# Cross-attention with layer norms and a top-two mixture of experts

A Trainium2 kernel in raw Bass, and a series of changes to it. Each change is traced through the code, then its result is given.

The kernel is written per engine: sync, tensor, scalar, vector and gpsimd each walk one common list of stages built by `stage_order` and run the stages that they own. Chunks of four batch items pass through a layer norm, the projections, scores, softmax, an output projection with residual, a second norm and a router, and token rows are then scattered to expert areas in `xs` for blocked expert matmuls. Several matmul operands are split into a rounded high part and a low remainder in float32r. Buffers such as `x1`, `zz` and `xr` rotate over two or three slots, and PSUM banks rotate through `bank` and `freed`. Named semaphores, waited on through `Waiter`, order the engines and guard each reuse of a slot.

## The inputs

The reference program's inputs, by name, type and shape:

~~~text
x: float32 [64, 128, 128]
ctx_768: float32 [64, 77, 96]
L0_xattn_q_w: float32 [128, 128]
L0_xattn_q_b: float32 [128]
L0_xattn_kv_w: float32 [96, 256]
L0_xattn_kv_b: float32 [256]
L0_xattn_proj_w: float32 [128, 128]
L0_xattn_proj_b: float32 [128]
L0_ffn_gamma: float32 [128]
L0_ffn_beta: float32 [128]
L0_ffn_router_w: float32 [8, 128]
L0_ffn_W1: float32 [8, 128, 512]
L0_ffn_W2: float32 [8, 512, 128]
~~~

## The kernel

This version passes the check below. Parts that the changes do not touch are left out, as marked.

~~~python
from contextlib import ExitStack
import concourse.bass as bass
from concourse import mybir
F = mybir.dt.float32
R = mybir.dt.float32r
U32 = mybir.dt.uint32
ALU = mybir.AluOpType
ACT = mybir.ActivationFunctionType
AX = mybir.AxisListType
NB, S, D = 64, 128, 128
CS, CD = 77, 96
H, HD = 16, 8
E, FF = 8, 512
BLK = 512
NBLK = (2 * NB * S + E * (BLK - 1)) // BLK
AREA = NB * S + BLK
K1 = 16
NYO = 8
ROW = 144
NC = NB // 4
NP = NB // 2
TC = 4 * S
KC = 4 * CS
SCALE = float(HD) ** -0.5
EPS = 1e-5
TEMP = 1.5
N_LDV, N_CV = 16, 21
ONE_EPS, EPS_EPS = 1.0 + EPS, EPS * EPS
PERIOD = 10.0
PAIR = dict(KD=-6.694, SC00=-1.342, SC01=0.953, SC10=2.794, SC11=4.894, MT=6.843, ND=7.500, ST00=10.494, EX00=10.544, ST01=12.046,
            EX01=12.714, ST10=13.726, EX10=13.776, ST11=15.168, EX11=15.954, PV=18.892, OE=19.384, OT=21.259, ON=24.460, PR=26.246)
CHUNK = dict(LX=-71.094, A0=-37.125, CT=-36.320, A1=-32.605, A2=-32.555, XH=-32.008, XP=-30.446, XT=-28.842, QP=-22.040, KP=-21.275,
             QL=-20.108, KL=-18.952, KG0=-14.102, QG0=-12.582, QG1=-12.010, KG1=-11.559, KG2=-11.147, KG3=-10.803, QG2=-7.132,
             QG3=-4.471, VP=3.685, B0=36.892, B1=37.204, B2=40.072, B3=40.122, XR=45.536, XS=47.646, ZT=48.719, RT=50.779,
             LT=50.829, LS=50.879, LE=50.929, TP0=51.516, TP1=54.578, TP2=54.628, TP3=54.678, TP4=54.728, TP5=54.778, TP6=54.828,
             TP7=56.287, TP8=58.612, TP9=59.378, TP10=60.094, TP11=61.382, TP12=61.726, RK=64.779, TP13=64.943, TP14=65.280,
             TP15=66.502, TP16=66.552)
SCATTER, SCATTER_GAP, LAYER = 66.0, 2.0, 0.8
class Sems:
    def __init__(self, nc, ctx):
        self.nc, self.ctx, self.made = nc, ctx, {}
    def __getitem__(self, name):
        if name not in self.made:
            self.made[name] = self.ctx.enter_context(self.nc.semaphore("s_" + name))
        return self.made[name]
class Waiter:
    def __init__(self, eng, sems):
        self.eng, self.sems, self.met = eng, sems, {}
    def wait_ge(self, name, value):
        if value > self.met.get(name, 0):
            self.met[name] = value
            self.eng.wait_ge(self.sems[name], value)
def stage_order():
    def named(name, n):
        stem = name.rstrip("0123456789")
        digits = name[len(stem):]
        if stem in ("SC", "ST", "EX"):
            return (stem, n, int(digits[0]), int(digits[1]))
        return (name, n) if stem in ("A", "B") else (stem, n, int(digits)) if digits else (name, n)
    timed = [(PERIOD * p + t, named(name, p)) for p in range(NP) for name, t in PAIR.items()]
    timed += [(2 * PERIOD * c + t, named(name, c)) for c in range(NC) for name, t in CHUNK.items()]
    end = PERIOD * (NP - 1) + PAIR["PR"]
    for c in range(NC):
        t = 2 * PERIOD * c
        if t + SCATTER <= end:
            timed += [(t + SCATTER + SCATTER_GAP * j, ("SW", c, j)) for j in range(8)]
        if c in COUNTED:
            i = COUNTED.index(c)
            steps = ([("PD",)] if c == NC - 1 else []) + [("TN", i, j) for j in range(3)]
            k = {2: 1, 3: 2}.get(i)
            if k:
                steps += [("TA", k, j) for j in range(13)] + [None] * 2 + [("TM", k), ("TE", k)] + [("TA", k, j) for j in range(13, 18) if k == 1]
            timed += [(t + CHUNK["TP13"] + 0.3 + 0.5 * j, step) for j, step in enumerate(steps) if step]
    for e_ in range(E):
        timed.append((30.0 * e_ + 10, ("WL", e_)))
        timed += [(30.0 * e_ + 25 + 10 * k, ("WS", e_, k)) for k in range(2)]
    timed.sort(key=lambda it: it[0])
    out = [step for t, step in timed if t <= end]
    late = [it for it in timed if it[0] > end]
    scatters = [("SW", c, j) for c in range(NC) for j in range(8) if 2 * PERIOD * c + SCATTER > end]
    loads = [step for t, step in late if step[0] == "SW"]
# ... lines 82 to 102 left out
COUNTED = (7, 10, 11, 15)
BANKED = ("XT", "QP", "CT", "KP", "QG", "KG", "VP", "MT", "OT", "ON", "PR", "ZT", "RT", "RK", "TM")
# ... lines 105 to 114 left out
NX = 6
LAG = 3
SHARED = 10
FIRST_SUM = 29
# ... lines 119 to 158 left out
def xattn_moe(nc, x, ctx_in, wa_in, kvw_in, wb_in, W1, W2, sel, cst, tok, spare, out):
    st = ExitStack()
    with st:
        sems = Sems(nc, st)
        def tile(ctx, name, shape, dt=F, n=1):
            ts = [ctx.enter_context(nc.sbuf_tensor(f"{name}_{i}" if n > 1 else name, shape, dt)) for i in range(n)]
            return ts[0] if n == 1 else ts
        xs = nc.dram_tensor("xs", (E * AREA + (E - 1) * BLK, ROW), F, kind="Internal").ap()
        wsd = nc.dram_tensor("wsd", (E, 4, 128, 512), F, kind="Internal").ap()
        ys = nc.dram_tensor("ys", (2 * NB * S + (2 * E - 1) * BLK, D), F, kind="Internal").ap()
        res = nc.dram_tensor("res", (NB, S, D), F, kind="Internal").ap()
# ... lines 170 to 242 left out
        P = tile(sa, "P", [CS, 4, 4, S], F, 4)
# ... lines 244 to 269 left out
        pt = lambda name, n: [st.enter_context(nc.psum_tensor(f"{name}{i}", [128, 512], F)) for i in range(n)]
        pm, po = pt("pm", 3), pt("po", 1)[0]
        pT = st.enter_context(nc.psum_tensor("pt", [128, 2, 512], F))
        ps = st.enter_context(nc.psum_tensor("ps", [128, 2, 512], F))
# ... lines 274 to 287 left out
        def bank(*step):
            s, n = uses[step]
            return pm[s], f"pm{s}", n
        def freed(*step):
            s, n = uses[step]
            return f"pm{s}", n + 1
# ... lines 294 to 297 left out
        def _(eng):
            w = Waiter(eng, sems)
            def load(dst, src, name):
                eng.dma_start(dst, src).then_inc(sems[name], 16)
            def x_load(c):
                load(xin[c % NX][:, :, :], x[4 * c:4 * c + 4].rearrange("b n d -> n b d"), f"lx{c % NX}")
            def c_load(c):
                load(cin[c % 3][:, :, :], ctx_in[4 * c:4 * c + 4].rearrange("b m d -> m b d"), f"lc{c % 3}")
# ... lines 306 to 328 left out
            def ND(p):
                c, i = p // 2, 2 * (p % 2)
                w.wait_ge(*freed("MT", p))
                load(qc[c % 2][24:128:32, i:i + 2, :, :].rearrange("p i g n -> p (i g) n").bitcast(F),
                     nm[p % 2][:, :].bitcast(F), f"nm{p % 2}")
            def XS(c):
                w.wait_ge("xr", 4 * c + 4)
                load(res[4 * c:4 * c + 4].rearrange("b n d -> n b d"), xr[c % 2][:, :, :], f"sx{c % 2}")
                if c == 0:
                    load(xs[E * AREA:, :].rearrange("(p q) w -> p (q w)", q=4), spare[BLK:, :].rearrange("(p q) w -> p (q w)", q=4), "pads")
            def WL(e_):
                s = e_ % 2
                w.wait_ge("wlo", 2 * (e_ - 1))
                load(wr[s][:, 0, :], W1[e_], f"wr{s}")
                load(wr[s][:, 1, :].rearrange("p (k d) -> p k d", k=4), W2v[e_], f"wr{s}")
            def WS(e_, k):
                if k:
                    w.wait_ge("wlo", 2 * e_ + 2)
                    load(wsd[e_].rearrange("a p w -> p a w"), ws[:, :, :].bitcast(F), "wst")
            def many(src, lo, hi, top):
                return list(nc.values_load_multi_w_load_instructions(src[0:1, lo:hi], engines=[mybir.EngineType.SP], min_val=0,
                                                                     max_val=top)[1])
            def PD():
                w.wait_ge("padi", 1)
                for at in many(padi, 0, E, E * AREA - BLK):
                    load(xs[bass.ds(at, BLK), :].rearrange("(p q) w -> p (q w)", p=128),
                         spare[0:BLK, :].rearrange("(p q) w -> p (q w)", p=128), "pads")
# ... lines 356 to 371 left out
            def BW1(u):
                w.wait_ge("wst", 16 * E)
                w.wait_ge("wlo", 2 * E)
                w.wait_ge("M1", 4 * (u - 2))
                if u == 1:
                    w.wait_ge(*freed("PR", NP - 1))
                load(w1[u % 3].bitcast(F), wsd[bass.ds(at_exp[u], 1), 0:2].rearrange("e a p w -> p (e a) w"), f"w1{u % 3}")
            def BW2(u):
                w.wait_ge("M2", 4 * (u - 2))
                load(w2[u % 3].bitcast(F), wsd[bass.ds(at_exp[u], 1), 2:4].rearrange("e a p w -> p (e a) w"), f"w2{u % 3}")
            def RL(c):
                w.wait_ge(*freed("PR", NP - 1))
                w.wait_ge(f"sx{c % 2}", 16 * (c // 2 + 1))
                load(rr[:, c, :], lines(rows_res, c), "rr")
# ... lines 386 to 405 left out
            for k in range(4):
                w.wait_ge(f"so{k}", 16 * (NC // 4))
        @block.tensor
        def _(eng):
            w = Waiter(eng, sems)
            def three(dst, wh, wl, xh_, xl, name):
                eng.matmul(dst, wl, xh_, start=True, stop=False)
                eng.matmul(dst, wh, xh_, start=False, stop=False)
                eng.matmul(dst, wh, xl, start=False, stop=True).then_inc(sems[name], 1)
            def XT(c):
                w.wait_ge("ld_a", 16)
                w.wait_ge("xh", 4 * c + 4)
# ... lines 418 to 421 left out
                ins.then_inc(sems["xT"], 1)
            def QP(c):
                w.wait_ge(*freed("XT", c))
                t, s, n = bank("QP", c)
                w.wait_ge(s, n)
                eng.matmul(t[:, :], qwf[:, :], xTf[:, :], start=True, stop=True).then_inc(sems["q"], 1)
            def CT(c):
                w.wait_ge("ld_a", 16)
                w.wait_ge(f"lc{c % 3}", 16 * (c // 3 + 1))
                t, s, n = bank("CT", c)
                w.wait_ge(s, n)
                for i in range(4):
                    ins = eng.transpose(t[0:CD, i * CS:(i + 1) * CS], cin[c % 3][:, i, :], idf[0:CS, 0:CS])
                ins.then_inc(sems["cT"], 1)
            def KP(c):
                w.wait_ge("ld_kv", 16)
                w.wait_ge(*freed("CT", c))
                t, s, n = bank("KP", c)
                w.wait_ge(s, n)
                eng.matmul(t[:, 0:KC], kwf[:, :], cf[c % 2][:, :], start=True, stop=True).then_inc(sems["k"], 1)
            def QG(c, g):
                w.wait_ge("c_sel", 4)
                w.wait_ge(*freed("QP", c))
                t, s, n = bank("QG", c, g)
                w.wait_ge(s, n)
                eng.matmul(t[:, :], selr[:, g, :], qh[:, :], start=True, stop=False)
                eng.matmul(t[:, :], selr[:, 4 + g, :], ql[:, :], start=False, stop=True).then_inc(sems["qc"], 1)
            def KG(c, g):
                w.wait_ge("c_sel", 2)
                w.wait_ge(*freed("KP", c))
                t, s, n = bank("KG", c, g)
                w.wait_ge(s, n)
                eng.matmul(t[:, 0:KC], selr[:, 8 + g, :], kh[:, :], start=True, stop=False)
                eng.matmul(t[:, 0:KC], selr[:, 12 + g, :], kl[:, :], start=False, stop=True).then_inc(sems["kc"], 1)
            def VP(c):
                w.wait_ge("ld_kv", 16)
                w.wait_ge(*freed("CT", c))
                t, s, n = bank("VP", c)
                w.wait_ge(s, n)
                for i in range(4):
                    ins = eng.matmul(t[0:CS, i * 128:(i + 1) * 128], cf[c % 2][:, i * CS:(i + 1) * CS], vwf[:, :],
                                     start=True, stop=True)
                ins.then_inc(sems["v"], 1)
            def SC(p, i, h):
# ... lines 466 to 472 left out
                ins.then_inc(sems["S"], 1)
            def MT(p):
                w.wait_ge("mx", 4 * p + 4)
                t, s, n = bank("MT", p)
                w.wait_ge(s, n)
                eng.transpose(t[0:32, 0:128], mx[p % 2][:, :], idf[:, :]).then_inc(sems["mT"], 1)
            def ST(p, i, h):
# ... lines 480 to 487 left out
                ins.then_inc(sems["T"], 1)
            def PV(p):
                c = p // 2
                w.wait_ge(*freed("VP", c))
                w.wait_ge("c_v", N_CV)
                w.wait_ge("p", 4 * p + 4)
# ... lines 494 to 499 left out
                ins.then_inc(sems["Og"], 1)
            def OT(p):
                w.wait_ge("osb", p + 1)
                t, s, n = bank("OT", p)
                w.wait_ge(s, n)
                for g in range(4):
                    ins = eng.transpose(t[:, g * 128:(g + 1) * 128], osb[p % 2][:, g, :], idf[:, :])
                ins.then_inc(sems["oX"], 1)
            def ON(p):
                w.wait_ge(*freed("OT", p))
                t, s, n = bank("ON", p)
                w.wait_ge(s, n)
                for i in range(2):
                    ins = eng.transpose(t[:, i * 128:(i + 1) * 128], on[p % 2][:, i, :], idf[:, :])
                ins.then_inc(sems["onT"], 1)
# ... lines 515 to 522 left out
            def ZT(c):
                w.wait_ge("zz", 4 * c + 4)
                t, s, n = bank("ZT", c)
                w.wait_ge(s, n)
                for i in range(4):
                    ins = eng.transpose(t[:, i * 128:(i + 1) * 128], zz[c % 2][:, i, 0:128], idf[:, :])
                ins.then_inc(sems["zT"], 1)
            def RT(c):
                w.wait_ge(*freed("ZT", c))
                t, s, n = bank("RT", c)
                w.wait_ge(s, n)
                for i in range(4):
                    ins = eng.matmul(t[:, i * 8:(i + 1) * 8], xn[c % 2][:, i * 128:(i + 1) * 128], rwf[:, :], start=True, stop=True)
                ins.then_inc(sems["rt"], 1)
# ... lines 537 to 548 left out
            def TM(k):
                w.wait_ge("ta", 13 if k == 1 else 31)
                t, s, n = bank("TM", k)
                w.wait_ge(s, n)
                m = 10 * (K1 if k == 1 else NBLK - K1)
                eng.matmul(t[:, 0:m], ones[:, :], flat(diag)[:, 0:m], start=True, stop=True).then_inc(sems["tm"], 1)
# ... lines 555 to 562 left out
            def M1(u, f):
                k = 4 * u + f
                w.wait_ge(f"w1{u % 3}", 16 * (u // 3 + 1))
                w.wait_ge("gl", u + 1)
                w.wait_ge("sh", k - 3)
                fs = slice(f * 128, (f + 1) * 128)
                three(hid[k % 4], w1[u % 3][:, 0, fs], w1[u % 3][:, 1, fs], gh[u % 2][:, :], gl[u % 2][:, :], "M1")
# ... lines 570 to 601 left out
        def _(eng):
            w = Waiter(eng, sems)
            def sel_copy(g):
                w.wait_ge(f"ld_sel{g}", 16)
                eng.copy(selr[:, (4 * g + 8) % 16:(4 * g + 8) % 16 + 4, :], stg[g][:, :, :]).then_inc(sems["c_sel"], 1)
            def XT(c):
                t, s, _ = bank("XT", c)
                w.wait_ge("xT", c + 1)
                w.wait_ge("q", c)
                eng.copy(xTf[:, :], t[:, :]).then_inc(sems[s], 1)
            def QP(c):
                t, _, _ = bank("QP", c)
                w.wait_ge("ld_a", 16)
                w.wait_ge("q", c + 1)
                w.wait_ge("qc", 4 * c)
                eng.activation(qh[:, :], t[:, :], ACT.Identity, bias=cols[:, 0:1]).then_inc(sems["qh"], 1)
            def CT(c):
                t, s, _ = bank("CT", c)
                w.wait_ge("cT", c + 1)
                if c >= 2:
                    w.wait_ge("v", c - 1)
                eng.copy(cf[c % 2][:, :], t[0:CD, 0:KC]).then_inc(sems[s], 1)
            def KP(c):
                t, _, _ = bank("KP", c)
                w.wait_ge("ld_a", 16)
                w.wait_ge("k", c + 1)
                w.wait_ge("kc", 4 * c)
                eng.activation(kh[:, :], t[:, 0:KC], ACT.Identity, bias=cols[:, 1:2]).then_inc(sems["kh"], 1)
            def QG(c, g):
                t, s, _ = bank("QG", c, g)
                w.wait_ge("qc", 4 * c + g + 1)
                if c >= 2:
                    w.wait_ge("T", 8 * (c - 1))
                eng.copy(qc[c % 2][:, :, g, :], t[:, :].rearrange("p (i n) -> p i n", i=4)).then_inc(sems[s], 1)
            def KG(c, g):
                t, s, _ = bank("KG", c, g)
                w.wait_ge("kc", 4 * c + g + 1)
                if c >= 2:
                    w.wait_ge("T", 8 * (c - 1))
                eng.activation(kc[c % 2][:, :, g, :], t[:, 0:KC].rearrange("p (i n) -> p i n", i=4), ACT.Identity,
                               bias=cols[:, 4:5]).then_inc(sems[s], 1)
            def MT(p):
                t, s, _ = bank("MT", p)
                w.wait_ge("mT", p + 1)
                if p >= 2:
                    w.wait_ge(f"nm{p % 2}", 16 * (p // 2))
                eng.copy(nm[p % 2][:, :], t[0:32, 0:128]).then_inc(sems[s], 1)
            def EX(p, i, h):
                w.wait_ge("T", 4 * p + 2 * i + h + 1)
                w.wait_ge("Og", p - 1)
                two = slice(2 * h, 2 * h + 2)
                eng.activation(P[(2 * p + i) % 4][:, two, :, :], pT[0:CS, :, :].rearrange("m j (g n) -> m j g n", g=4), ACT.Exp,
                               scale=SCALE).then_inc(sems["p"], 1)
            def OE(p):
                w.wait_ge("Og", p + 1)
                w.wait_ge("oX", p - 1)
                w.wait_ge("c_v", N_CV)
                eng.copy(osb[p % 2][:, :, :], po[:, :]).then_inc(sems["osb"], 1)
            def ON(p):
                t, s, _ = bank("ON", p)
                w.wait_ge("onT", p + 1)
                w.wait_ge("pr", p - 1)
                eng.copy(oT[p % 2][:, :, :], t[:, 0:256].rearrange("p (i d) -> p i d", i=2)).then_inc(sems[s], 1)
            def ZT(c):
                t, s, _ = bank("ZT", c)
                w.wait_ge("zT", c + 1)
                w.wait_ge("rt", c - 1)
                eng.activation(xn[c % 2][:, :], t[:, :], ACT.Identity, bias=cols[:, 3:4],
                               scale=cols[:, 2:3]).then_inc(sems[s], 1)
            def LE(c):
                w.wait_ge(*freed("RT", c))
                eng.activation(sm[c % 2][:, 1, :, :], sm[c % 2][:, 0, :, :], ACT.Exp, scale=1.0 / TEMP).then_inc(sems["r2"], 1)
            def WS(e_, k):
                s = e_ % 2
                w.wait_ge(f"wr{s}", 32 * (e_ // 2 + 1))
                w.wait_ge("wst", 16 * e_)
                eng.copy(ws[:, 2 * k, :], wr[s][:, k, :]).then_inc(sems["whi"], 1)
            def BT(u):
                w.wait_ge(*freed("PR", NP - 1))
                w.wait_ge("bT", u + 1)
                w.wait_ge("gl", u - 1)
                eng.activation(xnb[u % 2][:, :], pm[1][:, :], ACT.Identity, bias=cols[:, 3:4], scale=cols[:, 2:3]).then_inc(sems["xnb"], 1)
# ... lines 684 to 689 left out
                w.wait_ge("M2", k - 5)
                eng.activation(sh[k % 6][:, :], t, ACT.Silu).then_inc(sems["sh"], 1)
            def YC(u):
                if SHARED <= u < FIRST_SUM:
                    return
                w.wait_ge("yT", u)
                w.wait_ge("M2", 4 * u + 4)
                w.wait_ge("yX", u - 1)
                eng.copy(yT[u % 2][:, :], (pm[0], po)[u % 2][:, :]).then_inc(sems["yT"], 1)
            def YS(c):
                w.wait_ge("yr", c + 1)
                eng.dma_start(lines(rows_out, c), y0[c % 4][:, :]).then_inc(sems[f"so{c % 4}"], 16)
            for g in range(4):
                sel_copy(g)
            stages = {"XT": XT, "QP": QP, "CT": CT, "KP": KP, "QG": QG, "KG": KG, "MT": MT, "EX": EX, "OE": OE, "ON": ON,
                      "ZT": ZT, "LE": LE, "WS": WS, "BT": BT, "M1": M1, "YC": YC, "YS": YS}
            for name, *at in order:
                if name in stages:
                    stages[name](*at)
        @block.vector
        def _(eng):
            w = Waiter(eng, sems)
            def stats(c, k, src, *i4):
                if c >= 1:
                    w.wait_ge(f"mv{k}", 4 * c)
                for i in i4:
                    eng.bn_stats(bst[:, k, i, :], src[:, i, :]).then_inc(sems[f"bst{k}"], 1)
            def aggr(c, k):
                w.wait_ge(f"bst{k}", 4 * c + 4)
                if c >= 2:
                    w.wait_ge(f"rs{k}", c - 1)
                    w.wait_ge(f"nm_{k}", c - 1)
                for i in range(4):
                    eng.bn_aggr(mv[c % 2][:, k, i, :], bst[:, k, i, :]).then_inc(sems[f"mv{k}"], 1)
            def A0(c):
                w.wait_ge(f"lx{c % NX}", 16 * (c // NX + 1))
                stats(c, 0, xin[c % NX], 0, 1)
            def A1(c):
                w.wait_ge(f"lx{c % NX}", 16 * (c // NX + 1))
                stats(c, 0, xin[c % NX], 2, 3)
            def A2(c):
                aggr(c, 0)
            def QL(c):
                t, s, _ = bank("QP", c)
                w.wait_ge("qh", c + 1)
                w.wait_ge("qc", 4 * c)
                eng.scalar_tensor_tensor(ql[:, :], t[:, :], cols[:, 0:1], qh[:, :].bitcast(F), ALU.add, ALU.subtract).then_inc(sems[s], 1)
            def KL(c):
                t, s, _ = bank("KP", c)
                w.wait_ge("kh", c + 1)
                w.wait_ge("kc", 4 * c)
                eng.scalar_tensor_tensor(kl[:, :], t[:, 0:KC], cols[:, 1:2], kh[:, :].bitcast(F), ALU.add, ALU.subtract).then_inc(sems[s], 1)
            def VP(c):
                t, s, _ = bank("VP", c)
                w.wait_ge("v", c + 1)
# ... lines 745 to 752 left out
            def SC(p, i, h):
                w.wait_ge("S", 4 * p + 2 * i + h + 1)
                w.wait_ge("mT", p - 1)
                eng.tensor_reduce(mx[p % 2][:, :].rearrange("n (j i g) -> n g i j", j=4, i=2)[:, 2 * h:2 * h + 2, i, :],
                                  ps[:, :, 0:KC].rearrange("n g (j m) -> n g j m", j=4), AX.X, ALU.max, negate=True).then_inc(sems["mx"], 1)
            def XP(c):
                w.wait_ge("ld_b", 16)
                w.wait_ge("xh", 4 * c + 4)
                eng.tensor_tensor(xin[c % NX][:, :, :], xin[c % NX][:, :, :], pbb[:, :].unsqueeze(1).to_broadcast([128, 4, 128]),
                                  ALU.add).then_inc(sems["xp"], 1)
            def OT(p):
                t, s, _ = bank("OT", p)
                v = t[:, :].rearrange("p (h r) -> p h r", r=32)[:, :, 0:18].rearrange("p h (i r) -> p i h r", i=2)
                w.wait_ge("oX", p + 1)
                if p >= 2:
                    w.wait_ge(*freed("OT", p - 2))
                eng.reciprocal(rd[p % 2][:, :, :], v[:, :, :, 8]).then_inc(sems["rd"], 1)
                w.wait_ge("rd", p + 1)
                w.wait_ge("onT", p - 1)
                eng.tensor_tensor(on[p % 2][:, :, :].rearrange("p i (h d) -> p i h d", d=8), v[:, :, :, 0:8],
                                  rd[p % 2][:, :, :].unsqueeze(3).to_broadcast([128, 2, H, 8]), ALU.mult).then_inc(sems[s], 1)
            def PR(p):
                c, i = p // 2, 2 * (p % 2)
                t, s, _ = bank("PR", p)
                w.wait_ge("pr", p + 1)
                w.wait_ge("xp", c + 1)
                w.wait_ge("c_sel", 4)
                if c >= 3:
                    w.wait_ge("xr", 4 * (c - 2))
                eng.tensor_tensor(x1[c % 3][:, i:i + 2, :], t[:, 0:256].rearrange("p (i d) -> p i d", i=2), xin[c % NX][:, i:i + 2, :],
                                  ALU.add).then_inc(sems[s], 1)
            def B0(c):
                for p in (2 * c, 2 * c + 1):
                    w.wait_ge(*freed("PR", p))
                stats(c, 1, x1[c % 3], 0, 1)
            def B1(c):
                stats(c, 1, x1[c % 3], 2, 3)
            def B2(c):
                aggr(c, 1)
            after = dict(r1=1, r3=2, r4=3, r5=4, r6=8, r7=12, r8=13, oh=14, msk=15, msum=16, dst=17, tokf=18, psel=19, prow=20)
            def ready(c, name):
                if c >= 0:
                    w.wait_ge("router", 20 * c + after[name])
            def logits(c):
                return bank("RT", c)[0][:, 0:32].rearrange("p (i e) -> p i e", e=8)
            def LT(c):
                if c == 0:
                    w.wait_ge("ld_v", N_LDV)
                    eng.tensor_scalar(tsum[0][:, :], eoff[:, :], 1.0 / 128, None, ALU.mult).then_inc(sems["tsum"], 1)
                w.wait_ge("rt", c + 1)
                eng.tensor_reduce(s4[c % 2][:, 0, :], logits(c), AX.X, ALU.max).then_inc(sems["router"], 1)
            def LS(c):
                ready(c, "r1")
                eng.tensor_tensor(sm[c % 2][:, 0, :, :], logits(c), s4[c % 2][:, 0, :].unsqueeze(2).to_broadcast([128, 4, 8]),
                                  ALU.subtract).then_inc(sems[bank("RT", c)[1]], 1)
            def TP(c, k):
                b = c % 2
                p, r = sm[b], s4[b]
                if k == 0:
                    w.wait_ge("r2", c + 1)
                    eng.tensor_reduce(r[:, 1, :], p[:, 1, :, :], AX.X, ALU.add).then_inc(sems["router"], 1)
# ... lines 814 to 816 left out
                elif k == 2:
                    ready(c, "r4")
                    eng.tensor_tensor(p[:, 2, :, :], p[:, 1, :, :], r[:, 2, :].unsqueeze(2).to_broadcast([128, 4, 8]),
                                      ALU.mult).then_inc(sems["router"], 1)
                elif k in (3, 4):
                    ready(c, "r5")
# ... lines 823 to 831 left out
                elif k == 8:
                    ready(c, "r8")
                    w.wait_ge("ld_v", N_LDV)
                    eng.tensor_tensor(oh[b][:, :, :, :], iot[:, :, :].unsqueeze(1).to_broadcast([128, 2, 4, 8]),
                                      if8[b][:, :, 0:2].rearrange("p i k -> p k i").unsqueeze(3).to_broadcast([128, 2, 4, 8]),
# ... lines 837 to 841 left out
                elif k == 10:
# ... lines 843 to 847 left out
                    eng.tensor_tensor(msum[:, 2:6, :], msk[:, 2:6, :], msk[:, 1:5, :], ALU.add).then_inc(sems["router"], 1)
                    eng.tensor_tensor(zz[b][:, :, 128:136], msk[:, 2:6, :], p[:, 2, :, :], ALU.mult).then_inc(sems["wd"], 1)
                    eng.scalar_tensor_tensor(dst[:, :, :], oh[b][:, 1, :, :], float(NB * S),
                                             tokf[b][:, :].unsqueeze(2).to_broadcast([128, 4, 8]), ALU.mult,
                                             ALU.add).then_inc(sems["router"], 1)
                elif k == 11:
# ... lines 854 to 856 left out
                    ready(c, "dst")
                    eng.tensor_tensor(zz[b][:, :, 136:144], msk[:, 2:6, :], dst[:, :, :], ALU.mult).then_inc(sems["wd"], 1)
                    eng.tensor_scalar(tokf[(c + 1) % 2][:, :], tokf[b][:, :], float(TC), None, ALU.add).then_inc(sems["router"], 1)
                elif k == 12:
                    w.wait_ge("mcum", c + 1)
                    w.wait_ge("tsum", c + 1)
                    eng.tensor_tensor(tsum[(c + 1) % 2][:, :], tsum[c % 2][:, :], mcum[:, 4, :], ALU.add).then_inc(sems["tsum"], 1)
                elif k == 13:
                    t, s, _ = bank("RK", c)
                    w.wait_ge("rk", c + 1)
                    eng.tensor_tensor(pos[:, :, :], mcum[:, 0:4, :], t[:, 0:8].unsqueeze(1).to_broadcast([128, 4, 8]),
                                      ALU.add).then_inc(sems["pos" if c in COUNTED else s], 1)
                    if c == NC - 1:
                        eng.tensor_copy(padi[:, :], t[:, 8:16]).then_inc(sems["padi"], 1)
                    if c in COUNTED:
                        eng.tensor_tensor(cnt[:, COUNTED.index(c), :], t[:, 8:16], eoff[:, :], ALU.subtract).then_inc(sems[s], 1)
                elif k == 14:
                    w.wait_ge(*freed("RK", c))
                    eng.tensor_tensor(psel[:, :, :, :], oh[b][:, :, :, :], pos[:, :, :].unsqueeze(1).to_broadcast([128, 2, 4, 8]),
                                      ALU.mult).then_inc(sems["router"], 1)
                elif k == 15:
                    ready(c, "psel")
# ... lines 879 to 883 left out
            def WS(e_, k):
                s = e_ % 2
                w.wait_ge("whi", 2 * e_ + k + 1)
                eng.tensor_tensor(ws[:, 2 * k + 1, :], wr[s][:, k, :], ws[:, 2 * k, :].bitcast(F),
                                  ALU.subtract).then_inc(sems["wlo"], 1)
            def TN(i, j):
                c = COUNTED[i]
                dst = (near[:, :], mid[:, :], span[0][:, 16:24], span[1][:, 24:32])[i]
                if j == 0:
                    w.wait_ge(*freed("RK", c))
                    eng.tensor_scalar(cnti[:, 0, :], cnt[:, i, :], 0 if i == 2 else BLK - 1, None, ALU.add).then_inc(sems["tn"], 1)
                elif j == 1:
                    w.wait_ge("tn", 3 * i + 1)
                    eng.tensor_scalar(cnti[:, 1, :], cnti[:, 0, :], 9, 9, ALU.logical_shift_right,
                                      ALU.logical_shift_left).then_inc(sems["tn"], 1)
                else:
                    w.wait_ge("tn", 3 * i + 2)
                    eng.tensor_copy(dst, cnti[:, 1, :]).then_inc(sems["tn"], 1)
            def TA(k, j):
                x_ = k - 1
                n, m, nb = (16, 16, K1) if k == 1 else (24, 25, NBLK - K1)
                w.wait_ge("ta", 18 * x_ + j)
                step = lambda ins: ins.then_inc(sems["ta"], 1)
                if j == 0:
                    w.wait_ge("tn", 9 if k == 1 else 12)
                    w.wait_ge("ld_p", 32)
                    if k == 2:
                        w.wait_ge(*freed("PR", NP - 1))
                    if k == 1:
                        step(eng.tensor_tensor(span[0][:, 8:16], near[:, :], span[0][:, 16:24], ALU.min))
                    else:
                        step(eng.tensor_scalar(line[1][:, 1:2], p512[:, :], float(K1 * BLK), None, ALU.add))
                elif j == 1:
                    step(eng.tensor_tensor(segs[x_][:, :], span[x_][:, 8:8 + n], span[x_][:, 0:n], ALU.subtract))
                elif j == 2:
                    step(eng.tensor_tensor(cum[x_][:, :, :], tri24[:, 0:n, 0:n], segs[x_][:, :].unsqueeze(1).to_broadcast([128, n, n]),
                                           ALU.mult))
                elif j == 3:
# ... lines 922 to 924 left out
                elif j == 5:
                    if k == 2:
                        eng.tensor_scalar(gone[1][:, 24:25], upto[1][:, 24:25], -1.0, None, ALU.mult).then_inc(sems["tx"], 1)
                    step(eng.tensor_tensor(gone[x_][:, 0:n], span[x_][:, 0:n], upto[x_][:, 0:n], ALU.subtract))
                elif j == 6:
# ... lines 930 to 964 left out
            def BT(u):
                s = u % 2
                w.wait_ge(*freed("PR", NP - 1))
                w.wait_ge(f"xb{u % 3}", 16 * (u // 3 + 1))
                w.wait_ge(*freed("TM", 1 if u < K1 else 2))
                w.wait_ge("w4", u)
                eng.tensor_tensor(w8[:, :, :, :], xb[u % 3][:, :, 128:144].rearrange("p q (a e) -> p q a e", a=2),
                                  tab[:, u, 2:10].unsqueeze(1).unsqueeze(1).to_broadcast([128, 4, 2, 8]), ALU.mult).then_inc(sems["w8"], 1)
                w.wait_ge("xnb", u + 1)
                w.wait_ge("M1", 4 * (u - 1))
# ... lines 975 to 984 left out
            def M1(u, f):
                k = 4 * u + f
                w.wait_ge("sf", k + 1)
                w.wait_ge("sh", k + 1)
                w.wait_ge("M2", k - 5)
                eng.tensor_tensor(sl[k % 6][:, :], sf[k % 3][:, :], sh[k % 6][:, :].bitcast(F), ALU.subtract).then_inc(sems["sl"], 1)
# ... lines 991 to 998 left out
            def YT(u):
# ... lines 1000 to 1004 left out
                eng.tensor_tensor(yo[u % NYO][:, :, :], pm[1 if u < SHARED else 2][:, :].rearrange("p (q d) -> p q d", q=4),
                                  w4[u % (NYO + 4)][:, :, 0:1].to_broadcast([128, 4, 128]), ALU.mult).then_inc(sems["yo"], 1)
            def YA(c):
                k = c % 4
                w.wait_ge(f"cb{k}", 32 * (c // 4 + 1))
                eng.tensor_tensor(y1[k][:, :], y1[k][:, :], y0[k][:, :], ALU.add).then_inc(sems["ya"], 1)
                w.wait_ge("ya", c + 1)
                w.wait_ge("rr", 16 * NC)
                eng.tensor_tensor(y0[k][:, :], y1[k][:, :], rr[:, c, :], ALU.add).then_inc(sems["yr"], 1)
            eng.memset(po[:, :], 0.0).then_inc(sems["c_v"], 1)
# ... lines 1015 to 1018 left out
                eng.memset(v18[i][:, :, 1, :, 0:9], 0.0).then_inc(sems["c_v"], 1)
                eng.memset(v18[i][:, :, 1, :, 17], 1.0).then_inc(sems["c_v"], 1)
                eng.memset(osb[i][:, :, :], 0.0).then_inc(sems["c_v"], 1)
            eng.memset(ones[:, :], 1.0).then_inc(sems["c_v"], 1)
            eng.memset(msk[:, 0:2, :], 0.0).then_inc(sems["c_v"], 1)
            eng.memset(msum[:, 0:2, :], 0.0).then_inc(sems["c_v"], 1)
            eng.memset(mcum[:, 0, :], 0.0).then_inc(sems["c_v"], 1)
            for i in range(2):
                eng.memset(past[i][:, 0:1], 1.0).then_inc(sems["c_v"], 1)
                eng.memset(upto[i][:, 0:1], 0.0).then_inc(sems["c_v"], 1)
            eng.memset(past[1][:, 25:26], 0.0).then_inc(sems["c_v"], 1)
            eng.memset(span[0][:, 0:8], 0.0).then_inc(sems["c_v"], 1)
            stages = {"A0": A0, "A1": A1, "A2": A2, "QL": QL, "KL": KL,
                      "VP": VP, "SC": SC, "XP": XP, "OT": OT, "PR": PR, "B0": B0, "B1": B1, "B2": B2, "LT": LT, "LS": LS, "TP": TP, "WS": WS, "TN": TN, "TA": TA, "TE": TE, "BT": BT, "M1": M1,
                      "YC": YC, "YT": YT, "YA": YA}
            for name, *at in order:
                if name in stages:
                    stages[name](*at)
        @block.gpsimd
        def _(eng):
            w = Waiter(eng, sems)
            def clear(i):
                eng.memset(kd[i][:, :, :, :, :].bitcast(F), 0.0).then_inc(sems["c_kd"], 1)
            def apply(c, dst, src, shift, factor, name):
                for i in range(4):
                    eng.tensor_scalar(dst[:, i, :], src[:, i, :], shift[:, i:i + 1], factor[:, i:i + 1], ALU.add,
                                      ALU.mult).then_inc(sems[name], 1)
            def A2(c):
                b = c % 2
                w.wait_ge("c_v", N_CV)
                w.wait_ge("mv0", 4 * c + 4)
                eng.tensor_scalar(ve[b][:, 0, :], mv[b][:, 0, :, 1], EPS, None, ALU.add).then_inc(sems["ve0"], 1)
                eng.tensor_scalar(ng[b][:, 0, :], mv[b][:, 0, :, 0], -1.0, None, ALU.mult).then_inc(sems["nm_0"], 1)
                w.wait_ge("ve0", c + 1)
                eng.tensor_tensor(rs[b][:, 0, :], ve[b][:, 0, :], nhalf[:, 0, :], ALU.pow).then_inc(sems["rs0"], 1)
            def XH(c):
                w.wait_ge("xT", c - 1)
                w.wait_ge("rs0", c + 1)
                apply(c, xh[c % 2], xin[c % NX], ng[c % 2][:, 0, :], rs[c % 2][:, 0, :], "xh")
            def B2(c):
                b = c % 2
                w.wait_ge("mv1", 4 * c + 4)
                w.wait_ge("zz", 4 * (c - 1))
                w.wait_ge("xr", 4 * (c - 1))
                eng.tensor_scalar(ve[b][:, 1, :], mv[b][:, 1, :, 1], EPS, None, ALU.add).then_inc(sems["ve1"], 1)
                eng.tensor_scalar(ve[b][:, 2, :], mv[b][:, 1, :, 1], ONE_EPS, EPS_EPS, ALU.mult, ALU.add).then_inc(sems["ve1"], 1)
                eng.tensor_scalar(ng[b][:, 1, :], mv[b][:, 1, :, 0], -1.0, None, ALU.mult).then_inc(sems["nm_1"], 1)
                w.wait_ge("ve1", 2 * c + 2)
                eng.tensor_tensor(rs[b][:, 1:3, :], ve[b][:, 1:3, :], nhalf[:, :, :], ALU.pow).then_inc(sems["rs1"], 1)
                w.wait_ge("rs1", c + 1)
                eng.tensor_scalar(xg[b][:, 0, :], rs[b][:, 1, :], 1.0, None, ALU.add).then_inc(sems["xg"], 1)
                eng.tensor_tensor(xg[b][:, 1, :], rs[b][:, 1, :], ng[b][:, 1, :], ALU.mult).then_inc(sems["xg"], 1)
            def B3(c):
                w.wait_ge("zT", c - 1)
                if c >= 2:
                    w.wait_ge(f"sw{c % 2}", 128 * (c // 2))
                w.wait_ge("rs1", c + 1)
                w.wait_ge("nm_1", c + 1)
                apply(c, zz[c % 2][:, :, 0:128], x1[c % 3], ng[c % 2][:, 1, :], rs[c % 2][:, 2, :], "zz")
            def XR(c):
                b = c % 2
                w.wait_ge("xg", 2 * c + 2)
                w.wait_ge("c_sel", 4)
                if c >= 2:
                    w.wait_ge(f"sx{b}", 16 * (c // 2))
                for i in range(4):
                    eng.tensor_scalar(xr[b][:, i, :], x1[c % 3][:, i, :], xg[b][:, 0, i:i + 1], xg[b][:, 1, i:i + 1], ALU.mult,
                                      ALU.add).then_inc(sems["xr"], 1)
            def pace(*step):
                w.wait_ge("S", scored[step])
                w.wait_ge("M1", layered[step])
            def SW(c, j):
                b = c % 2
                pace("SW", c, j)
                w.wait_ge("idx", c + 1)
                w.wait_ge("wd", 2 * c + 2)
                w.wait_ge("zz", 4 * c + 4)
                at = bass.IndirectOffsetOnAxis(ap=idx[b][:, j:j + 1], axis=0)
                eng.indirect_dma_start(out=xs, out_offset=at, in_=zz[b][:, j % 4, :], in_offset=None).then_inc(sems[f"sw{b}"], 16)
            def SA(u, q):
                pace("SA", u, q)
                w.wait_ge("yo", u + 1)
                w.wait_ge("to", u + 1)
                at = bass.IndirectOffsetOnAxis(ap=to[u % (NYO + 4)][:, q:q + 1], axis=0)
                eng.indirect_dma_start(out=ys, out_offset=at, in_=yo[u % NYO][:, q, :], in_offset=None).then_inc(sems[f"ys{u % NYO}"], 16)
            clear(0)
            clear(1)
# ... lines 1106 to 1119 left out
def _constants():
# ... lines 1121 to 1125 left out
    iota = np.tile(np.arange(8), 4)
    rows = np.concatenate([tri24[0], [0.0], off, off, off, off, [E * AREA], iota, np.tile(np.arange(E), 3), [E - 1]]).astype(np.float32)
# ... lines 1128 to 1130 left out
def _tokens():
    import numpy as np
    own = np.arange(128).reshape(128, 1) + S * np.arange(4).reshape(1, 4)
    return own.astype(np.float32)
# ... lines 1135 to 1142 left out
def kernel(**inputs):
# ... lines 1144 to 1162 left out
    for name, a in args:
        a = np.ascontiguousarray(a)
        arrays[f"in_{name}"] = a
        aps.append(nc.dram_tensor(f"in_{name}", a.shape, mybir.dt.from_np(a.dtype), kind="ExternalInput").ap())
    o = nc.dram_tensor("out_0", (NB, S, D), F, kind="ExternalOutput").ap()
# ... lines 1168 to 1171 left out
~~~

## The check

Each version is built for the chip and then run in the instruction-level simulator with its race detector on. The run must end, and the outputs must be finite and agree with the reference within bounds. A version can fail by a data race (a PSUM bank conflict among them), a semaphore race, a deadlock, NaN or inf, wrong values, a read of memory that it has not written, or a refusal by the build. The simulator fills memory that was never written with NaN and refuses most reads of bytes that still belong to an earlier tile.

## Change 1, to the kernel above

This one passes the check and is taken as given; a later change starts from it.

~~~diff
--- before.py
+++ after.py
@@ -27,15 +27,19 @@
 N_LDV, N_CV = 16, 21
 ONE_EPS, EPS_EPS = 1.0 + EPS, EPS * EPS
 PERIOD = 10.0
-PAIR = dict(KD=-6.694, SC00=-1.342, SC01=0.953, SC10=2.794, SC11=4.894, MT=6.843, ND=7.500, ST00=10.494, EX00=10.544, ST01=12.046,
-            EX01=12.714, ST10=13.726, EX10=13.776, ST11=15.168, EX11=15.954, PV=18.892, OE=19.384, OT=21.259, ON=24.460, PR=26.246)
-CHUNK = dict(LX=-71.094, A0=-37.125, CT=-36.320, A1=-32.605, A2=-32.555, XH=-32.008, XP=-30.446, XT=-28.842, QP=-22.040, KP=-21.275,
-             QL=-20.108, KL=-18.952, KG0=-14.102, QG0=-12.582, QG1=-12.010, KG1=-11.559, KG2=-11.147, KG3=-10.803, QG2=-7.132,
-             QG3=-4.471, VP=3.685, B0=36.892, B1=37.204, B2=40.072, B3=40.122, XR=45.536, XS=47.646, ZT=48.719, RT=50.779,
-             LT=50.829, LS=50.879, LE=50.929, TP0=51.516, TP1=54.578, TP2=54.628, TP3=54.678, TP4=54.728, TP5=54.778, TP6=54.828,
-             TP7=56.287, TP8=58.612, TP9=59.378, TP10=60.094, TP11=61.382, TP12=61.726, RK=64.779, TP13=64.943, TP14=65.280,
-             TP15=66.502, TP16=66.552)
-SCATTER, SCATTER_GAP, LAYER = 66.0, 2.0, 0.8
+PAIR = (dict(KD=7.918, SC00=14.244, SC01=14.913, SC10=16.538, SC11=19.107, MT=22.522, ND=24.478, ST00=24.933, EX00=25.649,
+             ST01=27.129, EX01=27.348, ST10=31.862, EX10=31.912, ST11=34.098, EX11=34.148, PV=40.417, OE=40.517, OT=44.454,
+             ON=55.277, PR=64.271),
+        dict(KD=4.325, SC00=12.151, SC01=14.280, SC10=15.710, SC11=17.762, MT=20.724, ND=22.698, ST00=24.381, EX00=25.168,
+             ST01=26.246, EX01=27.351, ST10=28.568, EX10=28.618, ST11=32.998, EX11=34.196, PV=40.220, OE=40.270, OT=44.342,
+             ON=47.450, PR=65.998))
+CHUNK = dict(LX=-42.394, A0=-33.959, A1=-29.067, A2=-29.017, XH=-28.042, CT=-22.327, XP=-16.375, XT=-13.778, KP=-4.801, KL=-4.261,
+             QP=-2.005, QL=-0.524, KG0=2.959, KG1=3.507, KG2=3.706, KG3=4.463, QG0=6.788, QG1=7.908, QG2=12.483, QG3=12.533,
+             VP=13.311, B0=79.087, B1=84.045, B2=90.531, XR=111.429, B3=115.070, ZT=119.428, RT=124.468, LT=124.518, LS=124.568,
+             LE=126.172, TP0=127.975, TP1=130.603, TP2=132.959, TP3=133.009, TP4=133.059, TP5=133.109, TP6=133.159, TP7=133.209,
+             TP8=133.259, TP9=134.100, TP10=136.554, TP11=136.604, TP12=136.654, RK=140.166, TP13=140.267, TP14=140.317,
+             TP15=140.367, TP16=140.417, XS=143.779)
+SCATTER, SCATTER_GAP, LAYER = 135.114, 2.0, 0.8
 class Sems:
     def __init__(self, nc, ctx):
         self.nc, self.ctx, self.made = nc, ctx, {}
@@ -57,9 +61,9 @@
         if stem in ("SC", "ST", "EX"):
             return (stem, n, int(digits[0]), int(digits[1]))
         return (name, n) if stem in ("A", "B") else (stem, n, int(digits)) if digits else (name, n)
-    timed = [(PERIOD * p + t, named(name, p)) for p in range(NP) for name, t in PAIR.items()]
+    timed = [(PERIOD * p + t, named(name, p)) for p in range(NP) for name, t in PAIR[p % 2].items()]
     timed += [(2 * PERIOD * c + t, named(name, c)) for c in range(NC) for name, t in CHUNK.items()]
-    end = PERIOD * (NP - 1) + PAIR["PR"]
+    end = PERIOD * (NP - 1) + PAIR[(NP - 1) % 2]["PR"]
     for c in range(NC):
         t = 2 * PERIOD * c
         if t + SCATTER <= end:
@@ -776,7 +780,6 @@
                 t, s, _ = bank("PR", p)
                 w.wait_ge("pr", p + 1)
                 w.wait_ge("xp", c + 1)
-                w.wait_ge("c_sel", 4)
                 if c >= 3:
                     w.wait_ge("xr", 4 * (c - 2))
                 eng.tensor_tensor(x1[c % 3][:, i:i + 2, :], t[:, 0:256].rearrange("p (i d) -> p i d", i=2), xin[c % NX][:, i:i + 2, :],
@@ -796,9 +799,6 @@
             def logits(c):
                 return bank("RT", c)[0][:, 0:32].rearrange("p (i e) -> p i e", e=8)
             def LT(c):
-                if c == 0:
-                    w.wait_ge("ld_v", N_LDV)
-                    eng.tensor_scalar(tsum[0][:, :], eoff[:, :], 1.0 / 128, None, ALU.mult).then_inc(sems["tsum"], 1)
                 w.wait_ge("rt", c + 1)
                 eng.tensor_reduce(s4[c % 2][:, 0, :], logits(c), AX.X, ALU.max).then_inc(sems["router"], 1)
             def LS(c):
@@ -906,7 +906,6 @@
                 step = lambda ins: ins.then_inc(sems["ta"], 1)
                 if j == 0:
                     w.wait_ge("tn", 9 if k == 1 else 12)
-                    w.wait_ge("ld_p", 32)
                     if k == 2:
                         w.wait_ge(*freed("PR", NP - 1))
                     if k == 1:
@@ -1028,6 +1027,8 @@
                 eng.memset(upto[i][:, 0:1], 0.0).then_inc(sems["c_v"], 1)
             eng.memset(past[1][:, 25:26], 0.0).then_inc(sems["c_v"], 1)
             eng.memset(span[0][:, 0:8], 0.0).then_inc(sems["c_v"], 1)
+            w.wait_ge("ld_v", N_LDV)
+            eng.tensor_scalar(tsum[0][:, :], eoff[:, :], 1.0 / 128, None, ALU.mult).then_inc(sems["tsum"], 1)
             stages = {"A0": A0, "A1": A1, "A2": A2, "QL": QL, "KL": KL,
                       "VP": VP, "SC": SC, "XP": XP, "OT": OT, "PR": PR, "B0": B0, "B1": B1, "B2": B2, "LT": LT, "LS": LS, "TP": TP, "WS": WS, "TN": TN, "TA": TA, "TE": TE, "BT": BT, "M1": M1,
                       "YC": YC, "YT": YT, "YA": YA}
~~~

## Change 2, on top of change 1

~~~diff
--- before.py
+++ after.py
@@ -780,8 +780,10 @@
                 t, s, _ = bank("PR", p)
                 w.wait_ge("pr", p + 1)
                 w.wait_ge("xp", c + 1)
+                w.wait_ge("c_sel", 4)
                 if c >= 3:
                     w.wait_ge("xr", 4 * (c - 2))
+                    w.wait_ge("zz", 4 * (c - 2))
                 eng.tensor_tensor(x1[c % 3][:, i:i + 2, :], t[:, 0:256].rearrange("p (i d) -> p i d", i=2), xin[c % NX][:, i:i + 2, :],
                                   ALU.add).then_inc(sems[s], 1)
             def B0(c):
@@ -799,6 +801,9 @@
             def logits(c):
                 return bank("RT", c)[0][:, 0:32].rearrange("p (i e) -> p i e", e=8)
             def LT(c):
+                if c == 0:
+                    w.wait_ge("ld_v", N_LDV)
+                    eng.tensor_scalar(tsum[0][:, :], eoff[:, :], 1.0 / 128, None, ALU.mult).then_inc(sems["tsum"], 1)
                 w.wait_ge("rt", c + 1)
                 eng.tensor_reduce(s4[c % 2][:, 0, :], logits(c), AX.X, ALU.max).then_inc(sems["router"], 1)
             def LS(c):
@@ -906,6 +911,7 @@
                 step = lambda ins: ins.then_inc(sems["ta"], 1)
                 if j == 0:
                     w.wait_ge("tn", 9 if k == 1 else 12)
+                    w.wait_ge("ld_p", 32)
                     if k == 2:
                         w.wait_ge(*freed("PR", NP - 1))
                     if k == 1:
@@ -1027,8 +1033,6 @@
                 eng.memset(upto[i][:, 0:1], 0.0).then_inc(sems["c_v"], 1)
             eng.memset(past[1][:, 25:26], 0.0).then_inc(sems["c_v"], 1)
             eng.memset(span[0][:, 0:8], 0.0).then_inc(sems["c_v"], 1)
-            w.wait_ge("ld_v", N_LDV)
-            eng.tensor_scalar(tsum[0][:, :], eoff[:, :], 1.0 / 128, None, ALU.mult).then_inc(sems["tsum"], 1)
             stages = {"A0": A0, "A1": A1, "A2": A2, "QL": QL, "KL": KL,
                       "VP": VP, "SC": SC, "XP": XP, "OT": OT, "PR": PR, "B0": B0, "B1": B1, "B2": B2, "LT": LT, "LS": LS, "TP": TP, "WS": WS, "TN": TN, "TA": TA, "TE": TE, "BT": BT, "M1": M1,
                       "YC": YC, "YT": YT, "YA": YA}
~~~

The change adds a `zz` wait to `PR`, restores its `c_sel` wait and the `ld_p` wait in `TA`, and returns the `tsum[0]` setup to `LT`. Two things are to be checked: whether `xr` and `zz` at `4 * (c - 2)` cover every gpsimd read of `x1[c % 3]` before its rewrite, and whether `B3` can reach that count without needing vector work queued behind `PR`.

On gpsimd two stages read `x1[c % 3]`: `B3`, whose four instructions per chunk raise `zz`, and `XR`, whose four raise `xr`. The slot that `PR(2 * c)` rewrites held chunk c - 3, and 4 * (c - 2) is the count after chunks 0 to c - 3. The two waits cover all eight reads, although `XR` at 111.429 precedes `B3` at 115.070.

`B3(c - 3)` stands at 20c + 55.070 and `PR(2 * c)` at 20c + 64.271. `rs1` and `nm_1` depend on the vector engine's `B2(c - 3)` at 20c + 30.531. The `sw` count needs the scatters of chunk c - 5, listed up to 20c + 49.114, whose last `TP` step is at 20c + 40.417. `zT` at c - 4 needs `ZT(c - 5)` at 20c + 19.428. All of it precedes `PR` in the list, so no circle forms.

`c_sel` gets its four increments at the head of the scalar queue. `LT(0)` at 124.518 raises `tsum` to 1 before `TP(0, 12)` at 136.654 waits for it. The `ld_p` wait is the one that the kernel above carries, and the diff leaves its loads alone.

Verdict: it passes the check.

Result: the version passed the check.

## Change 3, on top of change 2

~~~diff
--- before.py
+++ after.py
@@ -780,10 +780,8 @@
                 t, s, _ = bank("PR", p)
                 w.wait_ge("pr", p + 1)
                 w.wait_ge("xp", c + 1)
-                w.wait_ge("c_sel", 4)
                 if c >= 3:
                     w.wait_ge("xr", 4 * (c - 2))
-                    w.wait_ge("zz", 4 * (c - 2))
                 eng.tensor_tensor(x1[c % 3][:, i:i + 2, :], t[:, 0:256].rearrange("p (i d) -> p i d", i=2), xin[c % NX][:, i:i + 2, :],
                                   ALU.add).then_inc(sems[s], 1)
             def B0(c):
@@ -1083,7 +1081,6 @@
             def XR(c):
                 b = c % 2
                 w.wait_ge("xg", 2 * c + 2)
-                w.wait_ge("c_sel", 4)
                 if c >= 2:
                     w.wait_ge(f"sx{b}", 16 * (c // 2))
                 for i in range(4):
~~~

The change removes the `c_sel` and `zz` waits from `PR` and the `c_sel` wait from `XR`, leaving their other waits in place. Two things are to be checked: whether `B3` has finished reading `x1[c % 3]` when `PR` rewrites that slot behind the `xr` wait alone, and whether the copies in `sel_copy` are ordered before the first writes of `PR` and `XR` by other waits.

`PR(2 * c)` on the vector engine reads a PSUM bank after `w.wait_ge("pr", p + 1)`. The tensor engine fills that bank, and its queue follows the common list: `ZT(c - 3)` at 20c + 59.428, then `PR(2 * c)` at 20c + 64.271. `ZT` opens with `w.wait_ge("zz", 4 * c + 4)`, which for chunk c - 3 is 4 * (c - 2): four increments from each `B3` up to `B3(c - 3)`. The PSUM page of the Trainium skill states that matmuls start and complete in program order. So `pr` at 2c + 1 implies that `B3(c - 3)` has read the slot, and the `xr` wait covers the other reader, `XR(c - 3)`.

Four `sel_copy` calls bring `c_sel` to 4. `QG(0, 0)` at 6.788 waits for that 4 on the tensor queue, ahead of `PR(0)` at 64.271, so `pr` at 1 follows every copy. `XR(0)` waits for `xg` at 2, raised by gpsimd's `B2(0)` after `mv1` reaches 4. That needs `bst1` at 4, and `B0(0)` first waits on `freed("PR", 0)` and `freed("PR", 1)`. Both first writes come after the copies.

Verdict: it passes the check.

Result: the version passed the check.

## Change 4, on top of change 2

~~~diff
--- before.py
+++ after.py
@@ -60,17 +60,17 @@
         digits = name[len(stem):]
         if stem in ("SC", "ST", "EX"):
             return (stem, n, int(digits[0]), int(digits[1]))
+        if stem == "B" and len(digits) > 1:
+            return ("B3", n, int(digits[1]))
         return (name, n) if stem in ("A", "B") else (stem, n, int(digits)) if digits else (name, n)
     timed = [(PERIOD * p + t, named(name, p)) for p in range(NP) for name, t in PAIR[p % 2].items()]
     timed += [(2 * PERIOD * c + t, named(name, c)) for c in range(NC) for name, t in CHUNK.items()]
     end = PERIOD * (NP - 1) + PAIR[(NP - 1) % 2]["PR"]
     for c in range(NC):
         t = 2 * PERIOD * c
-        if t + SCATTER <= end:
-            timed += [(t + SCATTER + SCATTER_GAP * j, ("SW", c, j)) for j in range(8)]
         if c in COUNTED:
             i = COUNTED.index(c)
-            steps = ([("PD",)] if c == NC - 1 else []) + [("TN", i, j) for j in range(3)]
+            steps = [("TN", i, j) for j in range(3)]
             k = {2: 1, 3: 2}.get(i)
             if k:
                 steps += [("TA", k, j) for j in range(13)] + [None] * 2 + [("TM", k), ("TE", k)] + [("TA", k, j) for j in range(13, 18) if k == 1]
~~~

The change gives `stage_order` a naming rule for split `B3` stages and stops it from timing the `SW` steps due by `end` and the `PD` step. Two things are to be checked: whether every `SW` step is still issued, so that `sw0` and `sw1` reach the counts `B3` awaits, and whether `PD` is still issued, so that the pad rows of `xs` are written before any read.

`end` is 310 + 65.998 = 375.998. The deleted lines listed the `SW` steps of chunks with 20c + 135.114 at or below that, which are chunks 0 to 12. The list `scatters` holds the complement, `if 2 * PERIOD * c + SCATTER > end`, which is chunks 13, 14 and 15. Each `SW(c, j)` raises `sw{c % 2}` by 16, so the first increments of `sw0` now come from chunk 14.

`B3(0)` and `B3(1)` pass, since the `sw` wait applies from c = 2. `B3(2)` then waits on gpsimd for `sw0` at 128. `SW(14, j)` runs on the same queue and needs `zz` at 60, which takes `B3(14)`, itself queued behind `B3(2)`. The engine waits for its own later work. `zz` stops at 8, so the tensor engine parks in `ZT(2)` needing 12, and the scalar engine's `ZT(2)` needs `zT` at 3.

The timed list also loses `("PD",)`, the step that writes pad rows of `xs`. It belonged to chunk 15, long after `B3(2)`, so the scatter fault is met first. The new naming rule matches no name in `CHUNK`.

Verdict: it deadlocks.

Result: the version deadlocked.

~~~text
DeadlockException: Deadlock detected!
simulate(): machine quiescent with 9 timeline(s) still parked — deadlock:
  Core 0: PL waits for an instruction of its own.
  Core 0: PL is stuck at I-13407 (EventSemaphore, just before kernel.py:1049): s_sw0 (Sem138) is 0 and must be >= 128. PL I-13862 (DMACopy, kernel.py:1102) would add 16, but comes 309 instructions after this wait, on the same engine; 7 more instructions would add to it.
  Core 0: ACT is stuck at I-8397 (EventSemaphore, just before kernel.py:673): s_zT (Sem189) is 2 and must be >= 3. PE I-3706 (Matmult, kernel.py:532) would add 1, but comes 4 instructions after I-3702, where PE is stuck; 13 more instructions would add to it.
[cut]
~~~
